# A change to a kernel

A Trainium2 kernel in raw Bass. Each change is traced through the code before it is run; then its result is given, and at the end why.

## The inputs

From the reference program:

~~~python
kernel_name = 'mk_lm_tower_d2_tok_ids512_r4_9d9d85'
~~~

The reference program's inputs, by name, type and shape:

~~~text
x: int32 [8, 256]
L0_tok_embed: float32 [8000, 128]
L0_tok_Wq: float32 [4, 128, 128]
L0_tok_bq: float32 [4, 128]
L0_tok_Wk: float32 [4, 128, 128]
L0_tok_bk: float32 [4, 128]
L0_tok_Wv: float32 [4, 128, 128]
L0_tok_bv: float32 [4, 128]
L0_tok_Wo: float32 [4, 128, 128]
L0_tok_bo: float32 [4, 128]
L0_tok_W1: float32 [4, 128, 512]
L0_tok_b1: float32 [4, 512]
L0_tok_W2: float32 [4, 512, 128]
L0_tok_b2: float32 [4, 128]
L0_tok_g1: float32 [4, 128]
L0_tok_be1: float32 [4, 128]
L0_tok_g2: float32 [4, 128]
L0_tok_be2: float32 [4, 128]
L0_tok_gf: float32 [128]
L0_tok_bf: float32 [128]
L0_attn_norm_gamma: float32 [128]
L0_attn_norm_beta: float32 [128]
L0_attn_w_qkv: float32 [128, 48]
L0_attn_w_out: float32 [16, 128]
L0_attn_b_out: float32 [128]
L0_attn_w_conv: float32 [1, 1, 33, 1]
L0_ffn_pin_w: float32 [256, 128]
L0_ffn_pin_b: float32 [128]
L0_ffn_router_w: float32 [128, 8]
L0_ffn_router_b: float32 [8]
L0_ffn_w1: float32 [8, 128, 512]
L0_ffn_b1: float32 [8, 512]
L0_ffn_w2: float32 [8, 512, 128]
L0_ffn_b2: float32 [8, 128]
L0_ffn_pout_w: float32 [128, 256]
L0_ffn_pout_b: float32 [256]
L0_ffn_ln_g: float32 [128]
L0_ffn_ln_b: float32 [128]
L1_attn_Wq: float32 [8, 128, 128]
L1_attn_bq: float32 [8, 128]
L1_attn_Wk: float32 [8, 128, 128]
L1_attn_bk: float32 [8, 128]
L1_attn_Wv: float32 [8, 128, 128]
L1_attn_bv: float32 [8, 128]
L1_attn_Wo: float32 [1024, 128]
L1_ffn_r_w1: float32 [128, 32]
L1_ffn_r_b1: float32 [32]
L1_ffn_r_w2: float32 [32, 3]
L1_ffn_r_b2: float32 [3]
L1_ffn_wq0: float32 [128, 128]
L1_ffn_wk0: float32 [128, 128]
L1_ffn_wv0: float32 [128, 128]
L1_ffn_wo0: float32 [128, 128]
L1_ffn_wq1: float32 [128, 128]
L1_ffn_wk1: float32 [128, 64]
L1_ffn_wv1: float32 [128, 64]
L1_ffn_wo1: float32 [128, 128]
L1_ffn_wq2: float32 [128, 128]
L1_ffn_wk2: float32 [128, 16]
L1_ffn_wv2: float32 [128, 16]
L1_ffn_wo2: float32 [128, 128]
~~~

## The kernel

This version passes the check below. Parts that the changes do not touch are left out, as marked.

~~~python
from contextlib import ExitStack
import concourse.bass as bass
from concourse import mybir
class Names:
    pass
F32 = mybir.dt.float32
BF16 = mybir.dt.bfloat16
I32 = mybir.dt.int32
ACT = mybir.ActivationFunctionType
ALU = mybir.AluOpType
AX = mybir.AxisListType
P = 128
B, S, D = 8, 256, 128
TOK = B * S
TILES = TOK // P
PAIRS = B // 2
PW = 2 * S
H, DK = 8, 16
SLOT = 32
EPS = 1e-5
LAYERS = 4
# ... lines 22 to 29 left out
        self.eng, self.sem, self.n = eng, sem, 0
# ... lines 31 to 34 left out
    def wait(self, n=None):
        self.eng.wait_ge(self.sem, self.n if n is None else n)
    def step(self, ins):
        self.mark(ins)
        self.wait()
# ... lines 40 to 48 left out
PINV_ITERS = 6
KSIZE = 33
KROW = 32
EXPERTS = 8
FREQ = S // 2 + 1
MT_ = B * P
MTOK = MT_ + B
MTILES = B + 1
# ... lines 57 to 74 left out
def mixer_places(order):
    bank, before, last, used = {}, {}, {}, {}
# ... lines 77 to 87 left out
        bank[item], before[item] = i, last.get(i)
        last[i], used[i] = item, n
    return bank, before
def token_mixer(nc, m, t, f, sem, settle, banks, stack):
    def sb(name, shape, dt=F32):
        return stack.enter_context(nc.sbuf_tensor(name, shape, dt))
    rows, cols, wqkv = sb("mx_rows", [P, 3, D]), sb("mx_cols", [P, 2]), sb("mx_wqkv", [P, 3 * DK])
    wqk = sb("mx_wqk", [P, KROW + DK])
    wout, wvT, vo = sb("mx_wout", [DK, D]), sb("mx_wvT", [DK, P]), sb("mx_vo", [P, D])
    T, X = sb("mx_T", [P, PAIRS, 4, D]), m.X
# ... lines 98 to 112 left out
    pv, w2 = sb("mx_pv", [P, PAIRS, D]), sb("mx_w2", [P, PAIRS, 2 * D])
# ... lines 114 to 116 left out
    place, before = mixer_places(order)
    half = [slice(0, 2), slice(2, 4)]
    blocks = ((0, slice(0, LM)), (1, slice(LM, P)))
    pairof = lambda buf, g: buf[:, 4 * g:4 * g + 4, :]
# ... lines 121 to 126 left out
        kind, g = key[0], key[-1]
# ... lines 128 to 138 left out
    with nc.Block() as block:
# ... lines 140 to 151 left out
            sp.wait_ge(sem["padded"], 1)
# ... lines 153 to 185 left out
                    pe.wait_ge(sem["xT_ready"], g + 1)
# ... lines 187 to 263 left out
                    product("B", hf, a, a).then_inc(sem["b_ready"], 1)
# ... lines 265 to 309 left out
        def _(act):
            for item in order:
# ... lines 312 to 336 left out
                                   ).then_inc(sem["xT_ready"], 1)
# ... lines 338 to 349 left out
                elif kind == "E31":
# ... lines 351 to 353 left out
                    for i in range(4):
                        ins = act.activation(e1[:, g, i // 2, i % 2, :], bank[:, S + i * LM:S + (i + 1) * LM], ACT.Exp,
                                             bias=nmax[:, g, 1 + i:2 + i], accum_out=sums[:, g, 2 + i:3 + i])
# ... lines 357 to 360 left out
                elif kind == "ET":
# ... lines 362 to 366 left out
                    act.activation(e1T[:, g].rearrange("p k n -> p (k n)"), bank[:, 2 * P:4 * P], ACT.Copy).then_inc(sem["e_copied"], 1)
# ... lines 368 to 380 left out
                elif kind == "B":
                    _, it, hf = item
                    act.wait_ge(sem["g_ready"], 2 * it + hf + 1)
                    act.activation(gg[:, half[hf], :], pinv_bank("G", hf), ACT.Copy).then_inc(sem["g_copied"], 1)
# ... lines 385 to 404 left out
                elif kind == "HN":
                    act.wait_ge(sem["h_psum"], PAIRS + 1)
                    act.activation(f.hT[:, MT_:MTOK], bank_of(item)[:, 0:B], ACT.Identity, bias=pinb[:, 0:1]).then_inc(sem["hT_ready"], 1)
        @block.vector
        def _(dve):
            chain = Link(dve, sem["mix_dve"])
            dve.memset(half8[:, :, :], -0.5)
            def statistics(stats, mv, g):
                for i in range(4):
                    ins = dve.bn_stats(stats[:, g % 2, i, :], m.R[:, 4 * g + i, :])
                chain.step(ins)
                for i in range(4):
                    ins = dve.bn_aggr(mv[:, g, i, :], stats[:, g % 2, i, :])
                chain.step(ins)
            def inner(it, hf, kind):
# ... lines 420 to 427 left out
                    dve.scalar_tensor_tensor(out=d[:, h, :], in0=pinv_bank("B", hf), scalar=-0.25, in1=a7[:, h, :], op0=ALU.mult, op1=ALU.add
                                             ).then_inc(sem["d_ready"], 1)
                else:
                    last = it == PINV_ITERS - 1
                    for i, (name, zz) in enumerate((("ZT", zT),) if last else (("Z", z), ("ZT", zT))):
                        dve.wait_ge(sem["zz_ready"], 4 * it + hf + 1 if last else 2 * n + i + 1)
                        dve.scalar_tensor_tensor(out=zz[:, h, :], in0=zz[:, h, :], scalar=3.25, in1=pinv_bank(name, hf),
                                                 op0=ALU.mult, op1=ALU.add).then_inc(sem["z_ready"], 1)
            for item in order:
                kind, g = item[0], item[-1]
                if kind == "F":
                    statistics(fstats, fmv, g)
                    dve.tensor_scalar(fve[:, g, :], fmv[:, g, :, 1], EPS, None, ALU.add)
                    dve.tensor_scalar(fnb[:, g, :], fmv[:, g, :, 0], -1.0, None, ALU.mult).then_inc(sem["f_stats"], 1)
# ... lines 442 to 446 left out
                elif kind == "H":
# ... lines 448 to 451 left out
                    dve.tensor_tensor(pairof(m.R, g), T[:, g], bc4(rows[:, 1, :]), ALU.add).then_inc(sem["h_ready"], 1)
# ... lines 453 to 468 left out
                elif kind == "M2":
                    dve.wait_ge(sem["sim2_ready"], g + 1)
                    chain.step(dve.tensor_reduce(nmax[:, g, 5:6], bank_of(("S2", g))[:, 0:LM], AX.X, ALU.max, negate=True))
                    dve.tensor_scalar(nmax[:, g, 5:6], nmax[:, g, 5:6], 1.0 / LG, None, ALU.mult).then_inc(sem["max2_ready"], 1)
# ... lines 473 to 478 left out
                elif kind == "A2":
                    dve.wait_ge(sem["exp2_ready"], g + 1)
                    chain.step(dve.reciprocal(sums[:, g, 0:1], sums[:, g, 0:1]))
                    dve.tensor_scalar(a2[:, g, :], e2[:, g, :], sums[:, g, 0:1], None, ALU.mult).then_inc(sem["a2_ready"], 1)
# ... lines 483 to 491 left out
                elif kind == "Z0":
# ... lines 493 to 500 left out
                    for src, dst in ((a2T, z), (a2, zT)):
                        dve.tensor_scalar(dst[:, :, :], src[:, :, :], allmax[:, 3:4], None, ALU.mult).then_inc(sem["scaled"], 1)
                elif kind in ("A", "B", "Z"):
                    inner(item[1], item[2], kind)
                elif kind == "CV":
                    dve.wait_ge(sem["bias_added"], g + 1)
                    dve.wait_ge(sem["conv_ready"], g + 1)
                    dve.tensor_tensor(flat(pairof(m.R, g)), flat(pairof(m.R, g)), bank_of(item), ALU.add).then_inc(sem["conv_added"], 1)
                elif kind == "Y":
                    dve.wait_ge(sem["conv_added"], g + 1)
                    dve.wait_ge(sem["y_ready"], g + 1)
                    for i in range(4):
                        b2, qt = i // 2, i % 2
                        R = m.R[:, 4 * g + i, :]
                        ins = dve.scalar_tensor_tensor(out=R, in0=bank_of(item)[:, (2 * qt + b2) * P:(2 * qt + b2 + 1) * P],
                                                       scalar=sums[:, g, 2 + 2 * qt + b2:3 + 2 * qt + b2], in1=R, op0=ALU.mult, op1=ALU.add)
# ... lines 517 to 520 left out
                elif kind == "R":
                    dve.wait_ge(sem["y_added"], g + 1)
                    statistics(fstats, fmv, g)
                    dve.tensor_scalar(fve[:, g, :], fmv[:, g, :, 1], EPS, None, ALU.add)
                    dve.tensor_scalar(fnb[:, g, :], fmv[:, g, :, 0], -1.0, None, ALU.mult).then_inc(sem["r_stats"], 1)
        @block.gpsimd
        def _(pool):
            chain = Link(pool, sem["mix_pool"])
            for item in order:
                kind, g = item[0], item[-1]
                if kind == "F":
                    pool.wait_ge(sem["f_stats"], g + 1)
                    chain.step(pool.tensor_tensor(frs[:, g, :], fve[:, g, :], half8[:, 0, :], ALU.pow))
                    pool.tensor_tensor(fnb[:, g, :], fnb[:, g, :], frs[:, g, :], ALU.mult).then_inc(sem["f_rstd"], 1)
                    if g == PAIRS - 1:
                        pool.memset(w2[:, :, :], 0.0).then_inc(sem["mix_consts"], 1)
                        pool.wait_ge(sem["mix_rows_loaded"], 32)
                elif kind == "H":
                    pool.wait_ge(sem["x_stats"], g + 1)
                    chain.step(pool.tensor_tensor(xrs[:, g, 1], xve[:, g, 1], half8[:, 1, :], ALU.pow))
                    pool.tensor_tensor(xnb[:, g, 1], xnb[:, g, 1], xrs[:, g, 1], ALU.mult).then_inc(sem["x_rstd"], 1)
                elif kind == "NR":
                    chain.step(pool.tensor_tensor(xrs[:, g, 0], xve[:, g, 0], half8[:, 0, :], ALU.pow))
                    pool.tensor_scalar(xs1[:, g, :], xrs[:, g, 0, :], 1.0, None, ALU.add)
                    chain.step(pool.tensor_tensor(xnb[:, g, 0], xnb[:, g, 0], xrs[:, g, 0], ALU.mult))
                    pool.wait_ge(sem["n_ready"], g + 1)
                    for i in range(4):
                        R = m.R[:, 4 * g + i, :]
                        ins = pool.tensor_scalar(R, R, xs1[:, g, i:i + 1], xnb[:, g, 0, i:i + 1], ALU.mult, ALU.add)
                    chain.step(ins)
# ... lines 551 to 559 stand in the diff
                elif kind == "R":
                    pool.wait_ge(sem["r_stats"], g + 1)
                    chain.step(pool.tensor_tensor(frs[:, g, :], fve[:, g, :], half8[:, 0, :], ALU.pow))
                    pool.tensor_tensor(fnb[:, g, :], fnb[:, g, :], frs[:, g, :], ALU.mult).then_inc(sem["r_rstd"], 1)
                elif kind == "X":
                    pool.wait_ge(sem["x_ready"], g + 1)
# ... lines 566 to 572 stand in the diff
        return stack.enter_context(nc.sbuf_tensor(name, shape, dt))
# ... lines 574 to 582 stand in the diff
    def w2_weights(j, expert):
        return f.w2[:, j], t.all["L0_ffn_w2"][expert].rearrange("a (c p) n -> p (a c) n", p=P)
# ... lines 585 to 598 stand in the diff
    hT, rw, rb, b2, w1, w2, b1 = f.hT, f.rw, f.rb, f.b2, f.w1, f.w2, f.b1
    lg, oh1, oh2, key = (sb(n, [P, MTILES, EXPERTS]) for n in ("lg", "oh1", "oh2", "key"))
# ... lines 601 to 629 stand in the diff
            chain.step(dve.tensor_tensor(key[:, :, :], lg[:, :, :], wide(top[:, k, :]), ALU.is_equal))
            chain.step(dve.tensor_tensor(key[:, :, :], key[:, :, :], every(rb[:, 1, :]), ALU.mult))
            chain.step(dve.tensor_reduce(top[:, 3, :], key[:, :, :], AX.X, ALU.max))
            chain.step(dve.tensor_tensor(oh[:, :, :], key[:, :, :], wide(top[:, 3, :]), ALU.is_equal))
            if k == 0:
                chain.step(dve.scalar_tensor_tensor(out=lg[:, :, :], in0=oh[:, :, :], scalar=-3.0e38, in1=lg[:, :, :],
                                                    op0=ALU.mult, op1=ALU.add))
        dve.tensor_tensor(top[:, 2, :], top[:, 1, :], top[:, 0, :], ALU.subtract).then_inc(sem["chosen"], 1)
        dve.wait_ge(sem["weights_exp"], 1)
        chain.step(dve.tensor_scalar(top[:, 4, :], top[:, 2, :], 1.0, None, ALU.add))
        chain.step(dve.reciprocal(top[:, 4, :], top[:, 4, :]))
        chain.step(dve.tensor_tensor(top[:, 5, :], top[:, 2, :], top[:, 4, :], ALU.mult))
        chain.step(dve.tensor_tensor(oh1[:, :, :], oh1[:, :, :], wide(top[:, 4, :]), ALU.mult))
# ... lines 643 to 718 stand in the diff
            pe.wait_ge(sem["gates_ready"], 1)
            for i0, cn, bank in spare:
                for i in range(cn):
# ... lines 722 to 829 stand in the diff
                chain.step(ins)
                for k in range(4):
                    ins = dve.bn_aggr(mv[:, n, i, k, :], stats[:, k, :])
                chain.step(ins)
# ... lines 834 to 848 stand in the diff
            pool.wait_ge(sem["loaded"], 16 * len(m.loads))
            for i in range(PAIRS):
                pool.tensor_tensor(pairof(m.R, i), pairof(m.R, i), bc4(beta), ALU.add).then_inc(sem["bias_added"], 1)
            for kind, i in order:
                if kind in ("SG", "AF"):
                    n = int(kind == "AF")
                    pool.wait_ge(sem["stats_ready"] if n else sem["g_stats"], i + 1)
                    chain.step(pool.tensor_tensor(rs[:, n, i, :], ve[:, n, i, :], m.mhalf[:, :], ALU.pow))
                    pool.tensor_tensor(nb[:, n, i, :], nb[:, n, i, :], rs[:, n, i, :], ALU.mult
                                       ).then_inc(sem["rstd_ready"] if n else sem["g_rstd"], 1)
    settle()
def moe_constants():
# ... lines 861 to 866 left out
    cos, sin = twice * np.cos(turn.T) / np.sqrt(S), -twice * np.sin(turn.T) / np.sqrt(S)
    sin[0] = sin[-1] = 0.0
    inv8 = np.zeros((B, B, S))
    inv8[np.arange(B), np.arange(B)] = cos[-1]
    arrays = {"option_rows": 3.0 * np.arange(1, P + 1)[:, None], "fwd": fwd.reshape(2, P, 2 * FREQ).transpose(1, 0, 2), "inv": np.concatenate([cos[:-1], sin[:-1]], axis=1),
              "inv8": inv8, "ramp": np.stack([cos.sum(0), sin.sum(0)])}
# ... lines 873 to 876 left out
WIDE_STEPS = ("WT", "VO", "P", "SC", "T", "AV")
HEAD_LOADS = 4
def head_loads(t, m, j, head):
    return ((m.l1_wqk[:, j], t.all["l1_qk"][head].rearrange("a p i n -> (a p) i n")),
            (m.l1_cols[:, j, :], t.all["l1_cols"][head].rearrange("a p i -> (a p) i")),
            (m.l1_wvT[:, j], t.all["l1_vT"][head].rearrange("a p n -> (a p) n")),
            (m.l1_wo[:, j], t.all["l1_o"][head].rearrange("a p n -> (a p) n")))
# ... lines 884 to 903 left out
def wide_attention(nc, m, t, sem, banks, stack, last_loads, chosen):
    def sb(name, shape, dt=F32):
        return stack.enter_context(nc.sbuf_tensor(name, shape, dt))
# ... lines 907 to 909 left out
    both = sb("l1_both", [P, 2, D + 1])
# ... lines 911 to 937 left out
    with nc.Block() as block:
        @block.sync
        def _(sp):
            for h in range(2, WH):
                sp.wait_ge(sem["vo_copied"], h - 1)
                for dst, src in head_loads(t, m, h % 2, slice(h, h + 1)):
                    sp.dma_start(dst, src).then_inc(sem["heads_loaded0"] if h % 2 == 0 else sem["heads_loaded1"], 16)
            for dst, src in last_loads:
                sp.dma_start(dst, src).then_inc(sem["loaded_ahead"], 16)
# ... lines 947 to 1038 left out
        def _(act):
            for item in act_order:
# ... lines 1041 to 1071 left out
                elif item[0] == "SC":
# ... lines 1073 to 1077 left out
                    for qt in range(2):
                        ins = act.activation(probs[:, n % 4, qt, :], sc[:, n % 3, qt * S:(qt + 1) * S], ACT.Exp,
                                             bias=shift[:, n % 3, qt:qt + 1], accum_out=sums[:, n % 4, qt:qt + 1])
# ... lines 1081 to 1146 left out
OPTIONS = 3
# ... lines 1148 to 1225 left out
def route_memory(nc, t, stack):
    r = Names()
    def sb(name, shape, dt=F32):
        return stack.enter_context(nc.sbuf_tensor(name, shape, dt))
    r.w1, r.b1, r.w2 = sb("r_w1", [P, RH]), sb("r_b1", [RH, 1]), sb("r_w2", [RH, OPTIONS])
    r.rows, r.wall = sb("r_rows", [P, 2, OPTIONS]), sb("wall", [P, OPTIONS, 4, D])
# ... lines 1232 to 1235 left out
    r.index = sb("r_index", [P, B], I32)
    r.heads = sb("r_heads", [P, H])
    r.options = nc.dram_tensor("option_weights", [P * OPTIONS, 4 * D], F32)
# ... lines 1239 to 1242 left out
def chosen_attention(nc, m, r, sem, banks, stack, prefix, out):
    def sb(name, shape, dt=F32):
        return stack.enter_context(nc.sbuf_tensor(prefix + name, shape, dt))
# ... lines 1246 to 1261 left out
    def weights(g, b, i, n=1):
        tiles = m.T if g < 2 else late
# ... lines 1264 to 1266 left out
        if (step, g) in turn:
# ... lines 1268 to 1273 left out
        if step in ("Aq", "Ak"):
# ... lines 1275 to 1277 left out
        if step in ("sq", "sk"):
# ... lines 1279 to 1281 left out
        elif step in ("lq", "lk"):
# ... lines 1283 to 1290 left out
        elif step in ("x0", "x1"):
# ... lines 1292 to 1295 left out
        elif step in ("so0", "so1"):
# ... lines 1297 to 1299 left out
    def sync_options(sp):
        rows = r.options.rearrange("(p o) n -> p o n", o=OPTIONS)
# ... lines 1302 to 1326 left out
    def tensor(pe, step, g):
# ... lines 1328 to 1361 left out
        elif step in ("Aq", "Ak"):
# ... lines 1363 to 1391 left out
        elif step in ("MT0", "MT1"):
# ... lines 1393 to 1398 left out
        elif step[0] == "S":
            b, u = int(step[1]), int(step[3])
            n, c = 16 * g + 8 * b + u, b * S
            hq, kt, hp = u // 4, (u // 2) % 2, u % 2
# ... lines 1403 to 1413 left out
        elif step[0:2] == "AV":
            b, j = int(step[2]), int(step[4])
            hq, kt = j // 2, j % 2
# ... lines 1417 to 1429 left out
        elif step in ("T10", "T11"):
# ... lines 1431 to 1438 left out
        elif step in ("T20", "T21"):
# ... lines 1440 to 1445 left out
        elif step in ("C10", "C11"):
# ... lines 1447 to 1453 left out
    def scalar(act, step, g):
# ... lines 1455 to 1460 left out
        elif step == "rr":
# ... lines 1462 to 1464 left out
            act.activation(r.hidden[:, g % 2], lin[turn[("mm", g)][0]][0:RH, 8:10].unsqueeze(2).broadcast_to([RH, 2, P]), ACT.Relu,
                           bias=r.b1[:, 0:1]).then_inc(sem["g_hidden_sb"], 1)
        elif step in ("pq", "pk"):
# ... lines 1468 to 1472 left out
        elif step in ("yq", "yk"):
# ... lines 1474 to 1482 left out
        elif step in ("mt0", "mt1"):
# ... lines 1484 to 1494 left out
        elif step in ("O0", "O1"):
# ... lines 1496 to 1499 left out
        elif step in ("t20", "t21"):
# ... lines 1501 to 1504 left out
    def vector(dve, chain, step, g):
# ... lines 1506 to 1514 left out
            ins.then_inc(sem["g_stats"], 1)
            dve.wait_ge(sem["g_stats"], g + 1)
        elif step == "rd":
# ... lines 1518 to 1520 left out
            lg = lin[turn[("mm", g)][0]][:, 16:16 + 2 * OPTIONS].rearrange("p (b o) -> p b o", b=2)
# ... lines 1522 to 1532 left out
        elif step in ("rq", "rk"):
# ... lines 1534 to 1547 left out
        elif step in ("TR0", "TR1"):
            b = int(step[2])
            ready(dve, "T1%d" % b, g)
            src = lin[turn[("T1%d" % b, g)][0]].rearrange("p (a c) -> p a c", c=SLOT)
# ... lines 1552 to 1555 left out
        elif step in ("C1d0", "C1d1"):
# ... lines 1557 to 1562 left out
            pool.wait_ge(sem["g_stats"], g + 1)
# ... lines 1564 to 1579 left out
        elif step in ("zq", "zk"):
# ... lines 1581 to 1583 left out
        elif step in ("Mp0", "Mp1"):
# ... lines 1585 to 1596 left out
def bc4(row):
    return row.unsqueeze(1).broadcast_to([P, 4, D])
def counters(nc, stack, stages):
# ... lines 1600 to 1603 left out
    made = [stack.enter_context(nc.semaphore("signal%d" % i)) for i in range(max(place.values()) + 1)]
    first, last = made[0].num, made[-1].num
# ... lines 1606 to 1613 left out
        def sb(name, shape, dt=F32):
            return stack.enter_context(nc.sbuf_tensor(name, shape, dt))
# ... lines 1616 to 1618 left out
        sem = dict(s)
# ... lines 1620 to 1629 left out
        m.ident, m.identb, m.mhalf = sb("ident", [P, P]), sb("identb", [P, P], BF16), sb("mhalf", [P, 4])
        m.R, m.xT = sb("R", [P, TILES, D]), sb("xT", [P, TOK])
        m.rows = sb("rows", [P, 3, D])
        banks = stack.enter_context(nc.psum_tensor("banks", [P, 8, PW], F32))
        m.norm_scratch = (sb("n_stats", [P, 4, 6]), sb("n_mv", [P, 3, 4, 2]), sb("n_vareps", [P, 3, 4]), sb("n_rstd", [P, 3, 4]),
                          sb("n_nmean", [P, 3, 4]))
        m.bank = [banks[:, 0, :], banks[:, 1, :]]
        sb("spare", [P, 56])
        with ExitStack() as small:
            tok_transformer(nc, m, t, sem, settle, banks, small)
        m.T, m.X = sb("T", [P, TILES, D]), sb("X", [P, TILES, D])
# ... lines 1641 to 1659 left out
    def sb(name, shape, dt=F32):
        return stack.enter_context(nc.sbuf_tensor(prefix + name, shape, dt))
# ... lines 1662 to 1679 left out
LAYER_PAIRS = LAYERS * PAIRS
STARTS = (0.0, 30.53, 60.92, 91.28, 121.7, 151.97, 182.49, 212.84, 243.18, 273.53, 303.89, 334.38, 364.76, 395.22,
          425.51, 455.72)
PLACES = {
# ... lines 1684 to 1715 left out
def places_of(engine):
    rows = [(STARTS[g] + at, step, g) for step, at in PLACES[engine] for g in range(LAYER_PAIRS)]
    last = LAYER_PAIRS - PAIRS
    return [(step, g) for _, step, g in sorted(rows) if (g < last or step not in ("C5", "C5c")) and (g < PAIRS or step not in START_STEPS)
            and (g >= 2 or step != "GA")]
def token_layers(nc, block, m, t, sem, banks, stack):
    def sb(name, shape, dt=F32):
        return stack.enter_context(nc.sbuf_tensor(name, shape, dt))
# ... lines 1724 to 1730 left out
    for step, g in order["pe"]:
        if step in LIN_STEPS:
# ... lines 1733 to 1752 left out
        if (step, g) in turn:
# ... lines 1754 to 1756 left out
        if step in ("Aq", "Ak"):
# ... lines 1758 to 1765 left out
        if step in ("C1", "C4"):
            return sem["sum_ready"], norm_at[(step, g)] + 1
        if step == "C5":
            return sem["xT_ready"], PAIRS + g + 1
# ... lines 1770 to 1781 left out
        for step, g in order["sync"]:
# ... lines 1783 to 1788 left out
                        sp.wait_ge(sem["xT_ready"], PAIRS * layer)
# ... lines 1790 to 1811 left out
    def _(pe):
# ... lines 1813 to 1819 left out
        for step, g in order["pe"]:
# ... lines 1821 to 1828 left out
                pe.wait_ge(sem["xT_ready"], g + 1)
# ... lines 1830 to 1860 left out
            elif step[0] == "S":
                b, u = int(step[1]), int(step[3])
                n, c = 16 * g + 8 * b + u, b * S
                hq, kt, hp = u // 4, (u // 2) % 2, u % 2
# ... lines 1865 to 1874 left out
            elif step[0:2] == "AV":
                b, j = int(step[2]), int(step[4])
                hq, kt = j // 2, j % 2
# ... lines 1878 to 1935 left out
    def _(act):
        for step, g in order["scalar"]:
# ... lines 1938 to 1941 left out
            elif step in ("pq", "pk"):
# ... lines 1943 to 1946 left out
                act.activation(m.parts[:, k, g % 2, 0 if k else 2], lin[turn[("Ak" if k else "Aq", g)][0]], ACT.Identity,
                               bias=w.qk_bias(l, k)).then_inc(sem["q_ready"], 1)
# ... lines 1949 to 2000 left out
                               ).then_inc(sem["xT_ready"], 1)
    @block.vector
    def _(dve):
        chain = Link(dve, sem["dve_chain"])
        for step, g in order["vector"]:
# ... lines 2006 to 2022 left out
            elif step == "Vc":
# ... lines 2024 to 2027 left out
                src = lin[turn[("V", g)][0]].rearrange("p (a h d) -> p a h d", a=4, h=H)
# ... lines 2029 to 2040 left out
            elif step in ("TR0", "TR1"):
# ... lines 2042 to 2044 left out
                src = lin[turn[key][0]].rearrange("p (a c) -> p a c", c=SLOT)
# ... lines 2046 to 2071 left out
                ins.then_inc(sem["stats_ready"], 1)
                dve.wait_ge(sem["stats_ready"], n + 1)
    @block.gpsimd
    def _(pool):
        chain = Link(pool, sem["pool_chain"])
        for step, g in order["gpsimd"]:
# ... lines 2078 to 2111 left out
                pool.wait_ge(sem["stats_ready"], norm_at[(norm, g)] + 1)
# ... lines 2113 to 2148 left out
    def sb(name, shape, dt=F32):
        return stack.enter_context(nc.sbuf_tensor(name, shape, dt))
# ... lines 2151 to 2168 left out
    w.w1, w.w2 = (lambda l: wff1[:, l % 2, :]), (lambda l: wff2[:, l % 2])
# ... lines 2170 to 2176 left out
        one = slice(l, l + 1)
# ... lines 2178 to 2306 left out
    t.ids, t.ident, t.positions, t.embed = aps["ids"], aps["ident"], aps["positions"], aps["L0_tok_embed"]
    t.tok_proj, t.tok_cols, t.tok_rows = aps["tok_proj"], aps["tok_cols"], aps["tok_rows"]
    t.attn_rows, t.attn_cols, t.taps, t.all = aps["attn_rows"], aps["attn_cols"], aps["taps"], aps
# ... lines 2310 to 2313 left out
~~~

## The check

Each version is built for the chip and then run in the instruction-level simulator with its race detector on. The run must end, and the outputs must be finite and agree with the reference within bounds. A version can fail by a data race, a semaphore race, a deadlock, NaN or inf, wrong values, a read of memory that it has not written, or a refusal by the build. The simulator fills memory that was never written with NaN and refuses most reads of bytes that still belong to an earlier tile.

## Change 1, to the kernel above

~~~diff
--- before.py
+++ after.py
@@ -551,9 +551,7 @@
                     pool.tensor_tensor(pairof(m.R, g), pairof(m.R, g), bc4(rows[:, 2, :]), ALU.add).then_inc(sem["bias_added"], 1)
                 elif kind == "E31" and g == 0:
                     pool.memset(f.hT[:, MTOK:], 0.0)
-                    for buf in (f.inv8[:, :, :], f.poutb[:, :], f.ramp[:, :]):
-                        ins = pool.memset(buf, 0.0)
-                    ins.then_inc(sem["padded"], 1)
+                    pool.memset(f.inv8[:, :, :], 0.0).then_inc(sem["padded"], 1)
                 elif kind == "SC":
                     pool.wait_ge(sem["row_max"], 1)
                     pool.partition_all_reduce(allmax[:, 0:2], rowcol[:, 8:10], P, bass.bass_isa.ReduceOp.max).then_inc(sem["all_max"], 1)
@@ -566,7 +564,7 @@
                     pool.tensor_tensor(pairof(m.R, g), pairof(m.R, g), pairof(X, g), ALU.add)
     settle()
 MOE_SEMS = ("logits_ready chosen weights_exp gates_ready gates_turned gates_copied "
-            "bias_ready bias_added_moe up_loaded w2_loaded up_ready hid_ready down_ready down_added irf_ready irf_copied ot_ready ot_copied g_stats g_rstd "
+            "rows_stored gates_load0 gates_load1 up_loaded w2_loaded up_ready hid_ready gated down_ready acc_copied of_ready of_copied ot_ready ot_copied g_stats g_rstd "
             "dve_chain pool_chain act_chain").split()
 def expert_memory(nc, t, stack):
     def sb(name, shape, dt=F32):
@@ -574,9 +572,9 @@
     f = Names()
     f.hT, f.rw = sb("hT", [P, MTILES * P]), sb("rw", [P, EXPERTS])
     f.rb, f.b2 = sb("rb", [P, 2, EXPERTS]), sb("b2", [EXPERTS, P])
-    f.w1, f.w2, f.b1 = sb("w1", [P, 2, 4 * P]), sb("w2", [P, 2, 4, P]), sb("b1", [P, 2, 4])
+    f.w1, f.w2, f.b1 = sb("w1", [P, WSLOTS, 4 * P]), sb("w2", [P, WSLOTS, 4, P]), sb("b1", [P, WSLOTS, 4])
     f.inv, f.inv8 = sb("inv", [P, 2 * S]), sb("inv8", [P, B, S])
-    f.pout, f.poutb, f.ramp = sb("pout", [P, 2, P]), sb("poutb", [P, P]), sb("ramp", [P, S])
+    f.pout, f.poutb = sb("pout", [P, 2 * P]), sb("poutb", [P, 2 * P])
     def up_weights(j, expert):
         return ((f.w1[:, j, :], t.all["L0_ffn_w1"][expert].rearrange("a p n -> (a p) n")),
                 (f.b1[:, j, :], t.all["ffn_b1"][expert].rearrange("a p n -> (a p) n")))
@@ -585,14 +583,19 @@
     f.up_weights, f.w2_weights = up_weights, w2_weights
     f.loads = up_weights(0, slice(0, 1)) + (w2_weights(0, slice(0, 1)),) + up_weights(1, slice(1, 2)) + (
         (f.rb[:, :, :], t.all["router_rows"].broadcast_to([P, 2, EXPERTS])), (f.b2[:, :], t.all["L0_ffn_b2"]),
-        (f.inv[:, :], t.all["inv"]), (f.pout[:, :, :], t.all["L0_ffn_pout_w"].rearrange("p (r n) -> p r n", r=2)))
-    f.padded = ((f.inv8[0:B, :, :], t.all["inv8"]), (f.poutb[0:2, :], t.all["L0_ffn_pout_b"].rearrange("(r n) -> r n", r=2)),
-                (f.ramp[0:2, :], t.all["ramp"]))
+        (f.inv[:, :], t.all["inv"]), (f.pout[:, :], t.all["L0_ffn_pout_w"]),
+        (f.poutb[:, :], t.all["L0_ffn_pout_b"].rearrange("(a n) -> a n", a=1).broadcast_to([P, 2 * P])))
+    f.padded = ((f.inv8[0:B, :, :], t.all["inv8"]),)
     return f
+WSLOTS = 3
+THIRD = MTOK // 3
+UNITS = 12
+THIRDS_LAST = (2, 0, 1)
+PAIR_AT = (3, 0, 1, 2)
 def back_order():
-    return [("DN", 0), ("DN", 1), ("IR", 0), ("DN", 2), ("IR", 1), ("OP", 0), ("IR", 2), ("OP", 1), ("SG", 0), ("IR", 3), ("OP", 2), ("XH", 0), ("IR", 4), ("OP", 3), ("SG", 1),
-            ("IR", 5), ("OP", 4), ("AF", 0), ("XH", 1), ("IR", 6), ("OP", 5), ("SG", 2), ("T", 0), ("IR", 7), ("OP", 6), ("AF", 1), ("XH", 2),
-            ("OP", 7), ("TR", 0), ("SG", 3), ("T", 1), ("AF", 2), ("XH", 3), ("TR", 1), ("T", 2), ("AF", 3), ("TR", 2), ("T", 3), ("TR", 3)]
+    return [("DN", 0), ("DN", 1), ("OF", 0), ("OF", 1), ("OF", 2), ("DN", 2), ("OF", 3), ("IV", 0), ("OF", 4), ("IV", 1), ("OF", 5), ("OF", 6), ("SG", 0),
+            ("IV", 2), ("IV", 3), ("OF", 7), ("OF", 8), ("XH", 0), ("SG", 1), ("IV", 4), ("IV", 5), ("AF", 0), ("XH", 1), ("SG", 2), ("T", 0), ("IV", 6), ("IV", 7),
+            ("AF", 1), ("XH", 2), ("TR", 0), ("SG", 3), ("T", 1), ("AF", 2), ("XH", 3), ("TR", 1), ("T", 2), ("AF", 3), ("TR", 2), ("T", 3), ("TR", 3)]
 def frequency_experts(nc, m, t, f, sem, settle, banks, stack):
     def sb(name, shape, dt=F32):
         return stack.enter_context(nc.sbuf_tensor(name, shape, dt))
@@ -601,29 +604,36 @@
     gates = sb("gates", [P, EXPERTS, MTILES])
     top = sb("top", [P, 6, MTILES])
     gT = sb("gT", [EXPERTS, MTILES * P])
-    acc = sb("acc", [P, MTILES, D])
-    hid = sb("hid", [P, 2, 4, MTOK])
-    spare = ((0, 4, 7), (4, 4, 6), (8, 1, 5))
-    yT = sb("yT", [P, 2, 2 * S])
+    rows = nc.dram_tensor("gate_rows", [EXPERTS, MTOK], F32)
+    every_gate = sb("every_gate", [P, EXPERTS, MTOK])
+    accT = sb("accT", [P, MTILES * P])
+    of = sb("of", [P, MTILES, 2 * P])
+    hid = sb("hid", [P, WSLOTS, 4, MTOK])
+    spare = ((0, 4, 4), (4, 4, 5), (8, 1, 6))
     stats, mv, ve = sb("bk_stats", [P, 4, 6]), sb("bk_mv", [P, 2, PAIRS, 4, 2]), sb("bk_ve", [P, 2, PAIRS, 4])
     rs, nb = sb("bk_rs", [P, 2, PAIRS, 4]), sb("bk_nb", [P, 2, PAIRS, 4])
-    inv, inv8, pout, poutb, ramp = f.inv, f.inv8, f.pout, f.poutb, f.ramp
+    inv, inv8, pout, poutb = f.inv, f.inv8, f.pout, f.poutb
     order = back_order()
     pairof = lambda buf, g: buf[:, 4 * g:4 * g + 4, :]
+    third = lambda k: slice(k * THIRD, (k + 1) * THIRD)
     gamma, beta = m.rows[:, 0, :], m.rows[:, 1, :]
-    def tiles_down(e, part):
-        tiles = list(range(MTILES)) if e < EXPERTS - 1 else [B] + list(range(B))
-        return tiles[4 * part:4 * part + 4]
-    def last_added(b):
-        return 3 * (EXPERTS - 1) + (b + 1) // 4 + 1
+    gates_load = [sem["gates_load0"], sem["gates_load1"]]
+    def tile_at(n):
+        return B if n == 0 else 2 * PAIR_AT[(n - 1) // 2] + (n - 1) % 2
+    def turned(n):
+        return banks[:, (0, 1, 7)[n % 3], 0:2 * P]
+    def parts_of(tile):
+        last = [k for k in range(3) if k * THIRD < (tile + 1) * P and tile * P < (k + 1) * THIRD]
+        return 1 + max(THIRDS_LAST.index(k) for k in last)
     def one(e):
         return slice(e, e + 1)
     def route(dve):
         chain = Link(dve, sem["dve_chain"])
         wide = lambda x: x.unsqueeze(2).broadcast_to([P, MTILES, EXPERTS])
         every = lambda x: x.unsqueeze(1).broadcast_to([P, MTILES, EXPERTS])
+        dve.memset(accT[:, MTOK:], 0.0)
         dve.wait_ge(sem["logits_ready"], 1)
-        chain.step(dve.tensor_tensor(lg[:, :, :], banks[:, 6, 0:MTILES * EXPERTS].rearrange("p (i e) -> p i e", e=EXPERTS),
+        chain.step(dve.tensor_tensor(lg[:, :, :], banks[:, 7, 0:MTILES * EXPERTS].rearrange("p (i e) -> p i e", e=EXPERTS),
                                      every(rb[:, 0, :]), ALU.add))
         for k, oh in enumerate((oh1, oh2)):
             chain.step(dve.tensor_reduce(top[:, k, :], lg[:, :, :], AX.X, ALU.max))
@@ -643,76 +653,75 @@
         chain.step(dve.tensor_tensor(oh2[:, :, :], oh2[:, :, :], wide(top[:, 5, :]), ALU.mult))
         dve.tensor_tensor(gates[:, :, :].rearrange("p e i -> p i e"), oh1[:, :, :], oh2[:, :, :], ALU.add
                           ).then_inc(sem["gates_ready"], 1)
-        for n, (i0, cn, bank) in enumerate(spare):
-            dve.wait_ge(sem["bias_ready"], n + 1)
-            dve.tensor_copy(acc[:, i0:i0 + cn, :].rearrange("p i d -> p (i d)"), banks[:, bank, 0:cn * P]
-                            ).then_inc(sem["bias_added_moe"], 1)
-        dve.wait_ge(sem["bias_added_moe"], len(spare))
         return chain
     with nc.Block() as block:
         @block.sync
         def _(sp):
             def up_load(e):
-                if e >= 2:
-                    sp.wait_ge(sem["hid_ready"], 9 * (e - 1))
-                if e >= 3:
+                if e >= WSLOTS:
+                    sp.wait_ge(sem["hid_ready"], UNITS * (e - WSLOTS + 1))
                     sp.wait_ge(sem["up_loaded"], 32 * (e - 2))
-                for dst, src in f.up_weights(e % 2, one(e)):
+                for dst, src in f.up_weights(e % WSLOTS, one(e)):
                     sp.dma_start(dst, src).then_inc(sem["up_loaded"], 16)
             def w2_load(e):
+                if e >= WSLOTS:
+                    sp.wait_ge(sem["down_ready"], 3 * (e - WSLOTS + 1))
                 if e >= 2:
-                    sp.wait_ge(sem["down_ready"], 3 * (e - 1))
                     sp.wait_ge(sem["w2_loaded"], 16 * (e - 1))
-                sp.dma_start(*f.w2_weights(e % 2, one(e))).then_inc(sem["w2_loaded"], 16)
+                sp.dma_start(*f.w2_weights(e % WSLOTS, one(e))).then_inc(sem["w2_loaded"], 16)
+            def gates_of(e):
+                if e >= 2:
+                    sp.wait_ge(gates_load[e % 2], 16 * (e // 2))
+                sp.dma_start(every_gate[:, e, :], rows[e:e + 1, :].broadcast_to([P, MTOK])).then_inc(gates_load[e % 2], 16)
+            up_load(2)
             w2_load(1)
-            up_load(2)
-            for e in range(2, EXPERTS):
-                if e + 1 < EXPERTS:
-                    up_load(e + 1)
+            w2_load(2)
+            sp.wait_ge(sem["gates_copied"], len(spare))
+            sp.dma_start(rows[:, :], gT[:, 0:MTOK]).then_inc(sem["rows_stored"], 16)
+            sp.wait_ge(sem["rows_stored"], 16)
+            for e in range(EXPERTS):
+                gates_of(e)
+                if e in (1, 3, 5):
+                    up_load(WSLOTS + e // 2)
+            for e in range(WSLOTS, EXPERTS):
                 w2_load(e)
+                if e + WSLOTS < EXPERTS:
+                    up_load(e + WSLOTS)
             for dst, src in m.loads:
                 sp.dma_start(dst, src).then_inc(sem["loaded"], 16)
             for dst, src in m.loads_ahead:
                 sp.dma_start(dst, src).then_inc(sem["loaded_ahead"], 16)
             sp.wait_ge(sem["up_loaded"], 32 * (EXPERTS - 2))
             sp.wait_ge(sem["w2_loaded"], 16 * (EXPERTS - 1))
+            for i in range(2):
+                sp.wait_ge(gates_load[i], 16 * EXPERTS // 2)
             sp.wait_ge(sem["loaded"], 16 * len(m.loads))
             sp.wait_ge(sem["loaded_ahead"], 16 * len(m.loads_ahead))
         @block.tensor
         def _(pe):
             def up(e):
-                j = e % 2
+                j = e % WSLOTS
                 if e >= 2:
                     pe.wait_ge(sem["up_loaded"], 32 * (e - 1))
                 for c in range(4):
-                    for k in range(2):
-                        n = 9 * e + 2 * c + k
+                    for k in range(3):
+                        n = UNITS * e + 3 * c + k
                         if n >= 4:
                             pe.wait_ge(sem["hid_ready"], n - 3)
-                        pe.matmul(banks[:, n % 4, :], w1[:, j, c * P:(c + 1) * P], hT[:, k * PW:(k + 1) * PW],
+                        pe.matmul(banks[:, n % 4, 0:THIRD], w1[:, j, c * P:(c + 1) * P], hT[:, third(k)],
                                   start=True, stop=True).then_inc(sem["up_ready"], 1)
-                n = 9 * e + 8
-                pe.wait_ge(sem["hid_ready"], n - 3)
+            def down(e, part):
+                j = e % WSLOTS
+                k = part if e < EXPERTS - 1 else THIRDS_LAST[part]
+                pe.wait_ge(sem["gated"], UNITS * e + 9 + k + 1)
+                if e and part == 0:
+                    pe.wait_ge(sem["w2_loaded"], 16 * e)
                 for c in range(4):
-                    ins = pe.matmul(banks[:, n % 4, c * B:(c + 1) * B], w1[:, j, c * P:(c + 1) * P],
-                                    hT[:, MT_:MTOK], start=True, stop=True)
-                ins.then_inc(sem["up_ready"], 1)
-            def down(e, part):
-                j, n = e % 2, 3 * e + part
-                if part == 0:
-                    pe.wait_ge(sem["hid_ready"], 9 * (e + 1))
-                    if e:
-                        pe.wait_ge(sem["w2_loaded"], 16 * e)
-                if n >= 2:
-                    pe.wait_ge(sem["down_added"], n - 1)
-                for k, i in enumerate(tiles_down(e, part)):
-                    rows = P if i < B else B
-                    for c in range(4):
-                        ins = pe.matmul(banks[0:rows, 4 + n % 2, k * P:(k + 1) * P], hid[:, j, c, i * P:i * P + rows], w2[:, j, c, :],
-                                        start=(c == 0), stop=(c == 3))
+                    ins = pe.matmul(banks[:, 4 + k, 0:THIRD], w2[:, j, c, :], hid[:, j, c, third(k)],
+                                    start=False, stop=(e == EXPERTS - 1 and c == 3))
                 ins.then_inc(sem["down_ready"], 1)
             for i in range(MTILES):
-                ins = pe.matmul(banks[:, 6, i * EXPERTS:(i + 1) * EXPERTS], hT[:, i * P:(i + 1) * P], rw[:, :],
+                ins = pe.matmul(banks[:, 7, i * EXPERTS:(i + 1) * EXPERTS], hT[:, i * P:(i + 1) * P], rw[:, :],
                                 start=True, stop=True)
             ins.then_inc(sem["logits_ready"], 1)
             up(0)
@@ -722,108 +731,96 @@
                     ins = pe.transpose(banks[0:EXPERTS, bank, i * P:(i + 1) * P], gates[:, :, i0 + i], m.ident[:, :])
                 ins.then_inc(sem["gates_turned"], 1)
             up(1)
-            for n, (i0, cn, bank) in enumerate(spare):
-                pe.wait_ge(sem["gates_copied"], n + 1)
-                for i in range(cn):
-                    c = (i0 + i) * P
-                    ins = pe.matmul(banks[:, bank, i * P:(i + 1) * P], gT[:, c:c + P], b2[:, :], start=True, stop=True)
-                ins.then_inc(sem["bias_ready"], 1)
-            pe.wait_ge(sem["bias_added_moe"], len(spare))
+            pe.wait_ge(sem["gates_copied"], len(spare))
+            for k in range(3):
+                pe.matmul(banks[:, 4 + k, 0:THIRD], b2[:, :], gT[:, third(k)], start=True, stop=False)
+            up(2)
             for e in range(EXPERTS - 1):
                 for part in range(3):
                     down(e, part)
-                if e + 2 < EXPERTS:
-                    up(e + 2)
+                if e + WSLOTS < EXPERTS:
+                    up(e + WSLOTS)
             for kind, i in order:
                 if kind == "DN":
                     down(EXPERTS - 1, i)
-                elif kind == "IR":
-                    if i >= 2:
-                        pe.wait_ge(sem["irf_copied"], i - 1)
-                    pe.wait_ge(sem["down_added"], last_added(i))
-                    pe.matmul(banks[:, i % 2, :], acc[:, i, :], inv[:, :], start=True, stop=False)
-                    pe.matmul(banks[:, i % 2, 0:S], acc[:, B, :], inv8[:, i, :], start=False, stop=True).then_inc(sem["irf_ready"], 1)
-                elif kind == "OP":
-                    pe.wait_ge(sem["irf_copied"], i + 1)
-                    if i == 0:
-                        pe.wait_ge(sem["down_added"], 3 * EXPERTS)
+                elif kind == "OF":
+                    tile = tile_at(i)
+                    pe.wait_ge(sem["acc_copied"], parts_of(tile))
+                    if i >= 3:
+                        pe.wait_ge(sem["of_copied"], i - 2)
+                    else:
+                        pe.wait_ge(sem["hid_ready"], UNITS * EXPERTS)
+                    pe.matmul(turned(i), accT[:, tile * P:(tile + 1) * P], pout[:, :], start=True, stop=True).then_inc(sem["of_ready"], 1)
+                elif kind == "IV":
+                    b = tile_at(i + 1)
+                    pe.wait_ge(sem["of_copied"], i + 2)
                     for kt in range(2):
                         c = ((i % 2) * 2 + kt) * P
                         o = banks[:, 2 + i // 2, c:c + P]
                         for r in range(2):
-                            pe.matmul(o, yT[:, i % 2, r * S + kt * P:r * S + (kt + 1) * P], pout[:, r, :], start=(r == 0), stop=False)
-                        ins = pe.matmul(o, ramp[:, kt * P:(kt + 1) * P], poutb[:, :], start=False, stop=True)
+                            pe.matmul(o, inv[:, r * S + kt * P:r * S + (kt + 1) * P], of[:, b, r * P:(r + 1) * P], start=(r == 0), stop=False)
+                        ins = pe.matmul(o, inv8[:, b, kt * P:(kt + 1) * P], of[:, B, 0:P], start=False, stop=True)
                     ins.then_inc(sem["ot_ready"], 1)
                 elif kind == "TR":
                     pe.wait_ge(sem["xhat_ready"], i + 1)
                     if i >= 2:
                         pe.wait_ge(sem["xT_ready"], i - 1)
                     for k in range(4):
-                        ins = pe.transpose(banks[:, 6 + i % 2, k * P:(k + 1) * P], m.T[:, 4 * i + k, :], m.ident[:, :])
+                        ins = pe.transpose(banks[:, 6 + i % 2, k * P:(k + 1) * P], m.T[:, 4 * PAIR_AT[i] + k, :], m.ident[:, :])
                     ins.then_inc(sem["lin_ready0"], 1)
         @block.scalar
         def _(act):
             for e in range(EXPERTS):
-                j = e % 2
+                j = e % WSLOTS
                 if e >= 2:
                     act.wait_ge(sem["up_loaded"], 32 * (e - 1))
-                    act.wait_ge(sem["down_ready"], 3 * (e - 1))
+                if e >= WSLOTS:
+                    act.wait_ge(sem["down_ready"], 3 * (e - WSLOTS + 1))
                 for c in range(4):
-                    for k in range(2):
-                        n = 9 * e + 2 * c + k
-                        if n == 5:
+                    for k in range(3):
+                        n = UNITS * e + 3 * c + k
+                        if n == 7:
                             act.wait_ge(sem["chosen"], 1)
                             act.activation(top[:, 2, :], top[:, 2, :], ACT.Exp).then_inc(sem["weights_exp"], 1)
-                        if n == 11:
+                        if n == 14:
                             for i, (i0, cn, bank) in enumerate(spare):
                                 act.wait_ge(sem["gates_turned"], i + 1)
                                 act.activation(gT[:, i0 * P:(i0 + cn) * P], banks[0:EXPERTS, bank, 0:cn * P], ACT.Copy
                                                ).then_inc(sem["gates_copied"], 1)
                         act.wait_ge(sem["up_ready"], n + 1)
-                        act.activation(hid[:, j, c, k * PW:(k + 1) * PW], banks[:, n % 4, :], ACT.Gelu,
+                        act.activation(hid[:, j, c, third(k)], banks[:, n % 4, 0:THIRD], ACT.Gelu,
                                        bias=b1[:, j, c:c + 1]).then_inc(sem["hid_ready"], 1)
-                n = 9 * e + 8
-                act.wait_ge(sem["up_ready"], n + 1)
-                for c in range(4):
-                    ins = act.activation(hid[:, j, c, MT_:MTOK], banks[:, n % 4, c * B:(c + 1) * B], ACT.Gelu,
-                                         bias=b1[:, j, c:c + 1])
-                ins.then_inc(sem["hid_ready"], 1)
             for kind, i in order:
-                if kind == "IR":
-                    act.wait_ge(sem["irf_ready"], i + 1)
-                    if i >= 2:
-                        act.wait_ge(sem["ot_ready"], i - 1)
-                    act.activation(yT[:, i % 2, :], banks[:, i % 2, :], ACT.Copy).then_inc(sem["irf_copied"], 1)
+                if kind == "DN":
+                    k = THIRDS_LAST[i]
+                    act.wait_ge(sem["down_ready"], 3 * (EXPERTS - 1) + i + 1)
+                    act.activation(accT[:, third(k)], banks[:, 4 + k, 0:THIRD], ACT.Copy).then_inc(sem["acc_copied"], 1)
                 elif kind == "XH":
                     act.wait_ge(sem["g_rstd"], i + 1)
                     for k in range(4):
-                        ins = act.activation(m.X[:, 4 * i + k, :], banks[:, 2 + i, k * P:(k + 1) * P], ACT.Identity,
+                        ins = act.activation(m.X[:, 4 * PAIR_AT[i] + k, :], banks[:, 2 + i, k * P:(k + 1) * P], ACT.Identity,
                                              scale=rs[:, 0, i, k:k + 1], bias=nb[:, 0, i, k:k + 1])
                     ins.then_inc(sem["ot_copied"], 1)
                 elif kind == "T":
                     act.wait_ge(sem["rstd_ready"], i + 1)
                     for k in range(4):
-                        ins = act.activation(m.T[:, 4 * i + k, :], m.R[:, 4 * i + k, :], ACT.Identity,
+                        ins = act.activation(m.T[:, 4 * PAIR_AT[i] + k, :], m.R[:, 4 * PAIR_AT[i] + k, :], ACT.Identity,
                                              scale=rs[:, 1, i, k:k + 1], bias=nb[:, 1, i, k:k + 1])
                     ins.then_inc(sem["xhat_ready"], 1)
                 elif kind == "TR":
                     act.wait_ge(sem["lin_ready0"], i + 1)
-                    act.activation(m.xT[:, i * PW:(i + 1) * PW], banks[:, 6 + i % 2, :], ACT.Copy).then_inc(sem["xT_ready"], 1)
+                    g = PAIR_AT[i]
+                    act.activation(m.xT[:, g * PW:(g + 1) * PW], banks[:, 6 + i % 2, :], ACT.Copy).then_inc(sem["xT_ready"], 1)
         @block.vector
         def _(dve):
             chain = route(dve)
             for e in range(EXPERTS):
-                for part in range(3):
-                    n = 3 * e + part
-                    dve.wait_ge(sem["down_ready"], n + 1)
-                    if e:
-                        dve.wait_ge(sem["down_added"], 3 * e if e == EXPERTS - 1 else n - 2)
-                    for k, i in enumerate(tiles_down(e, part)):
-                        rows = P if i < B else B
-                        a = acc[0:rows, i, :]
-                        ins = dve.scalar_tensor_tensor(out=a, in0=banks[0:rows, 4 + n % 2, k * P:(k + 1) * P],
-                                                       scalar=gates[0:rows, e, i:i + 1], in1=a, op0=ALU.mult, op1=ALU.add)
-                    ins.then_inc(sem["down_added"], 1)
+                dve.wait_ge(gates_load[e % 2], 16 * (e // 2 + 1))
+                for c in range(4):
+                    for k in range(3):
+                        dve.wait_ge(sem["hid_ready"], UNITS * e + 3 * c + k + 1)
+                        h = hid[:, e % WSLOTS, c, third(k)]
+                        dve.tensor_tensor(h, h, every_gate[:, e, third(k)], ALU.mult).then_inc(sem["gated"], 1)
             def statistics(n, i, source):
                 for k in range(4):
                     ins = dve.bn_stats(stats[:, k, :], source(k))
@@ -834,15 +831,19 @@
                 dve.tensor_scalar(ve[:, n, i, :], mv[:, n, i, :, 1], EPS, None, ALU.add)
                 return dve.tensor_scalar(nb[:, n, i, :], mv[:, n, i, :, 0], -1.0, None, ALU.mult)
             for kind, i in order:
-                if kind == "SG":
+                if kind == "OF":
+                    dve.wait_ge(sem["of_ready"], i + 1)
+                    dve.tensor_tensor(of[:, tile_at(i), :], turned(i), poutb[:, :], ALU.add).then_inc(sem["of_copied"], 1)
+                elif kind == "SG":
                     dve.wait_ge(sem["ot_ready"], 2 * i + 2)
                     statistics(0, i, lambda k: banks[:, 2 + i, k * P:(k + 1) * P]).then_inc(sem["g_stats"], 1)
                 elif kind == "AF":
+                    g = PAIR_AT[i]
                     dve.wait_ge(sem["ot_copied"], i + 1)
-                    dve.wait_ge(sem["bias_added"], i + 1)
-                    chain.step(dve.tensor_tensor(pairof(m.X, i), pairof(m.X, i), bc4(gamma), ALU.mult))
-                    chain.step(dve.tensor_tensor(pairof(m.R, i), pairof(m.R, i), pairof(m.X, i), ALU.add))
-                    statistics(1, i, lambda k: m.R[:, 4 * i + k, :]).then_inc(sem["stats_ready"], 1)
+                    dve.wait_ge(sem["bias_added"], g + 1)
+                    chain.step(dve.tensor_tensor(pairof(m.X, g), pairof(m.X, g), bc4(gamma), ALU.mult))
+                    chain.step(dve.tensor_tensor(pairof(m.R, g), pairof(m.R, g), pairof(m.X, g), ALU.add))
+                    statistics(1, i, lambda k: m.R[:, 4 * g + k, :]).then_inc(sem["stats_ready"], 1)
         @block.gpsimd
         def _(pool):
             chain = Link(pool, sem["pool_chain"])
~~~

### Trace

1. Hunks in order.
 - Pool E31 step: memsets of `f.poutb` and `f.ramp` dropped; `padded` now rides on the `inv8` memset.
 - `MOE_SEMS`: five names out (`bias_ready`, `bias_added_moe`, `down_added`, `irf_ready`, `irf_copied`), seven in.
 - `expert_memory`: three slots for w1, w2, b1; flat `pout`; `poutb` broadcast to 128 partitions; `ramp` gone; `WSLOTS`, `THIRD`, `UNITS`, `THIRDS_LAST`, `PAIR_AT`.
 - `back_order`: IR/OP become OF/IV.
 - Buffers: DRAM `gate_rows`, `every_gate`, `accT`, `of`, a three-slot `hid`; transposed gates in banks 4, 5, 6; logits in bank 7.
 - Sync: three-slot loads, gate rows stored and broadcast back.
 - PE: thirds of tokens, down accumulated in banks 4 to 6 over all experts, then OF and IV.
 - ACT: Gelu by thirds, `accT` copies, pair permutation.
 - DVE: gating of `hid` in place, bias add of `of`, permuted AF.

2. Constants. MTOK = 1024 + 8 = 1032, THIRD = 344 columns = 1376 bytes, under one bank. UNITS = 4 chunks * 3 thirds = 12. The last slice is 688:1032. `gT` has 1152 columns and all are copied: 512 + 512 + 128.

3. Sync loads. `up_load(2)` has no wait; slot 2 has no earlier user. `w2_load(1)`, then `w2_load(2)` waits `w2_loaded` 16. `up_load(3)` waits `hid_ready` 12 and `up_loaded` 32; `up_load(4)` 24 and 64; `up_load(5)` 36 and 96; `up_load(6)` 48 and 128; `up_load(7)` 60 and 160. `w2_load(3)` waits `down_ready` 3 and `w2_loaded` 32; `w2_load(7)` 15 and 96. Final waits: 32*6 = 192 and 16*7 = 112, matching six and seven loads. Can a wait be met by a mixture? The Trainium skill (DMA) warns that two DMAs in flight can fill one count. Here each later load waits for the full earlier total, and the two DMAs of one `up_load` are waited for together at multiples of 32. Closed.

4. Gate rows. ACT writes `gT` and increments `gates_copied` three times; sync waits 3, stores, waits `rows_stored` 16, then broadcasts row e. `gates_of(e)` alternates two semaphores: e=2 waits 16 on the first, e=7 waits 48 on the second. DVE waits `16 * (e // 2 + 1)`: 16, 16, 32, ..., 64. The DRAM read is behind the store's full count, and the final 64 matches four loads each.

5. Start of the pipeline: is there a cycle? PE: logits, `up(0)`, wait `gates_ready`, transposes, `up(1)`. ACT at n=7 waits `chosen`, which needs only the logits, then gives `weights_exp`. PE in `up(0)` at n=11 needs `hid_ready` 8, which ACT reaches after n=7. ACT at n=14 waits `gates_turned`; PE transposes before `up(1)`. Then PE waits `gates_copied` 3 and writes b2 products to banks 4, 5, 6. No cycle so far.

6. Middle. `up(2)` waits `up_loaded` 32, issued first. `down(0,0)` waits `gated` 10, which needs `every_gate` row 0. Sync reaches that after `gates_copied`; its later blocks need `hid_ready` 12, 24, 36, all fed by `up(0)` to `up(2)` without any down. Then `w2_load(3)` needs `down_ready` 3. `up(3)` waits `up_loaded` 64 and ACT for e=3 waits `down_ready` 3, both given earlier. `up(6)` waits 160, needing `up_load(6)`, behind `down_ready` 3 and `hid_ready` 48: PE has done `down(3)` by then. `down(5)` waits `w2_loaded` 80; `w2_load(5)` is behind `up_load(7)`, needing `hid_ready` 60 from `up(4)`. `up(4)` stands before `down(2)`. No cycle.

7. `hid` reuse. ACT writes slot e%3 for e=3 after `down_ready` 3, and those downs waited for `gated` 10, 11, 12. Down of third k reads all four c; `gated` counts for c=0..2 are below 12e+9+k+1. The DVE write follows `hid_ready` of exactly that piece. Ordered.

8. PSUM accumulation. Does anything clear bits of banks 4 to 6 mid-sum? The Trainium skill (PSUM) says a starting matmul clears its whole bank in the quadrants written. After the b2 products (`start=True`, one per bank), ups go to banks 0 to 3 and OF to 0, 1, 7. The first IV into bank 4 is IV 4, after OF 5, whose tile 2 has `parts_of` = 3, so all three copies are done. The b2 products cover all 128 partitions and 344 columns. The sums stay intact.

9. Gating arithmetic. `hid * gate[token]` through w2, plus b2 times gates, equals the former gated sum, transposed: `accT` is [D, token]. `w2[:, j, c, :]` as stationary gives D rows. Correct.

10. Tail order. `tile_at` for 0..8: 8, 6, 7, 0, 1, 2, 3, 4, 5. `parts_of`: tiles 8, 6, 7 need 1; 0 and 1 need 2; 2 to 5 need 3. Copies are in order third 2, 0, 1. Tile 5 covers 640:768, thirds 1 and 2: 3 is right. OF 0 to 2 wait `hid_ready` 96 before taking banks 0, 1, 7. OF i>=3 waits `of_copied` i-2, the previous user of its bank. PE's OF 3 stands after DN 2, so its wait for 2 can be met; OF 5's wait for 3 too.

11. Tile 8 of `accT`: are columns 1032:1152 written? `dve.memset(accT[:, MTOK:], 0.0)` precedes `gates_ready` on DVE, whose queue is strict FIFO per the Trainium skill (TensorE), and each intervening `chain.step` waits. PE waited `gates_ready`. Columns 1024:1032 come with the first copy. No unwritten byte is read.

12. IV i waits `of_copied` i+2, which is OF i+1 and includes OF 0. `inv` [frequency, time] with `of` [frequency, n] gives [time, n]. The Nyquist term uses `inv8[:, b]` with rows 8 and up zero against finite `of`. Bias: `ramp` held the sums of cos and sin over all frequencies including the last; adding `poutb` to each frequency row gives the same, since the last sine row is zero. The values agree.

13. Pair permutation. IV 0 and 1 are batches 6, 7 in bank 2; XH 0 writes tiles of pair 3; AF 0 waits `bias_added` 4; T and TR use the same `PAIR_AT`. `rs` and `nb` are by position in both Pool and ACT. TR 0 takes bank 6 (copied), TR 1 bank 7, whose last reader OF 8 is covered by IV 7's wait for 9. DVE reaches SG 0 after OF 6; PE issues IV 1 before OF 5. SG 1 needs IV 3, before OF 7. No cycle. IV starts in a bank with finished groups clear only bits, not data.

14. Operands. `of` add has one PSUM input; DVE gating is all SBUF. The `pout` and `poutb` shapes are 256 columns each. The loops issuing `f.loads` and `f.padded` are left out.

15. Space. Printed residents while experts run: about 36 KB in `m`, 30 KB in `f`, 103 KB here (`hid` 49536, `every_gate` 33024, `of` 9216), near 169 KB against about 213 KB usable. The preloaded weights of the next stage are left out, so the total cannot be formed; a gap of some 44 KB remains for them.

16. Weighing. No fault was found. The riskiest new access is the cross-expert accumulation in banks 4 to 6 together with their reuse by IV; `parts_of` reaching 3 at OF 5 closes it. The remaining doubt is unseen SBUF use and the unseen load loops. The forecast is a pass.

Verdict before the run: it passes the check (chance of passing: 87 in 100).

### Result

The version passed the check.

## Why change 1 passed

A near version failed with a data race:

~~~text
PsumBankConflict: PSUM bank conflict (core 0): DVE READ(banks) and the earlier PE WRITE(banks) both use PSUM bank 0, partitions 0-31, and nothing orders them: the earlier instruction is PE instruction #3028 and engine DVE is only synchronized with PE instructions through #3027.
Prior Instruction I-9863 :  PE Matmult wait:S[signal21]>=96 out=[dt.float32@banks_set+256:[[4096, 128], [1, 256]]] in=[dt.float32@pout_set:[[256, 128], [1, 256]], dt.float32@accT_set+768:[[1152, 128], [1, 128]]] start_tensor_calc=True stop_tensor_calc=True tile_size=(128, 128) tile_position=(0, 0)  update:S[signal27]++1
[cut]
~~~

From that version to this one:

~~~diff
--- before.py
+++ after.py
@@ -622,5 +622,5 @@
         return B if n == 0 else 2 * PAIR_AT[(n - 1) // 2] + (n - 1) % 2
     def turned(n):
-        return banks[:, (n // 2) % 2, (n % 2) * 2 * P:(n % 2 + 1) * 2 * P]
+        return banks[:, (0, 1, 7)[n % 3], 0:2 * P]
     def parts_of(tile):
         last = [k for k in range(3) if k * THIRD < (tile + 1) * P and tile * P < (k + 1) * THIRD]
@@ -747,6 +747,6 @@
                     tile = tile_at(i)
                     pe.wait_ge(sem["acc_copied"], parts_of(tile))
-                    if i >= 4:
-                        pe.wait_ge(sem["of_copied"], i - 3)
+                    if i >= 3:
+                        pe.wait_ge(sem["of_copied"], i - 2)
                     else:
                         pe.wait_ge(sem["hid_ready"], UNITS * EXPERTS)
~~~

The easiest place to break is the rotation of the OF outputs, because PE writes them while DVE is still adding the bias to earlier ones. `turned` returns bank `(0, 1, 7)[n % 3]`, so three consecutive tiles use three different banks. The previous user of OF i's bank is OF i-3, and `pe.wait_ge(sem["of_copied"], i - 2)` is met only after DVE has read that one.

The near version put two tiles in each bank: OF 0 at columns 0 to 255 of bank 0, OF 1 at 256 to 511. The message names a PE write to `banks_set+256` that reads `accT_set+768`. That is tile 6, hence OF 1. Its `>=96` equals `UNITS * EXPERTS`, the wait for i below 4. DVE was synchronized through #3027, likely OF 0, whose `of_ready` it had waited for. Its read is therefore likely OF 0's half of the bank, beside the unordered write of OF 1.

The deciding rule is in the message and in the Trainium skill (PSUM): two engines may not touch the same bank and quadrant unordered, even at disjoint columns. On a chip such an overlap raises `PSUM_COLLISION` and can give wrong reads; not run there.

The trace in hindsight. The forecast was right. Step 10 decided it: OF 0 to 2 take banks 0, 1 and 7 after `hid_ready` 96, and each later OF waits `of_copied` i-2, its bank's previous user. That closes the pair the near version raced on, although step 16 ranked the accumulation in banks 4 to 6 as the riskier place.

The recount agrees: `parts_of` gives 1, 1, 1, 2, 2, 3, 3, 3, 3 in OF order, and the printed buffers come to near 169 KB.

Steps 14 and 15 left two doubts resting on left-out lines: the loops issuing `f.loads` and `f.padded`, and the unseen SBUF use. The pass settles both for the build and the simulator.

To carry over. When a change has PE fill small PSUM outputs that another engine drains one at a time, map each output to its bank, not its columns. Then check that the wait before each write covers the last reader of that whole bank.
